# A change to a kernel

A Trainium2 kernel in raw Bass. Each change is traced through the code before it is run; then its result is given, and at the end why.

## The inputs

From the reference program:

~~~python
kernel_name = 'mk_conv_preact_d4_conv_nchw128_r4_88e4a0'
~~~

The reference program's inputs, by name, type and shape:

~~~text
x: float32 [16, 32, 32, 32]
L0_conv_router_w: float32 [128, 8]
L0_conv_w1: float32 [8, 128, 512]
L0_conv_w2: float32 [8, 256, 128]
L1_conv_w_om: float32 [27, 32, 3, 3]
L1_conv_b_om: float32 [27]
L1_conv_w: float32 [32, 32, 3, 3]
L1_conv_b: float32 [32]
L1_conv_gamma: float32 [32]
L1_conv_beta: float32 [32]
L1_conv_bn_mean: float32 [32]
L1_conv_bn_var: float32 [32]
L2_conv_W_enc: float32 [32, 256]
L2_conv_b_enc: float32 [256]
L2_conv_log_dt: float32 [256]
L2_conv_A_log_real: float32 [256, 4]
L2_conv_A_imag: float32 [256, 4]
L2_conv_C_real: float32 [256, 4]
L2_conv_C_imag: float32 [256, 4]
L2_conv_D: float32 [256]
L2_conv_W_glu: float32 [256, 512]
L2_conv_b_glu: float32 [512]
L2_conv_ln_gamma: float32 [256]
L2_conv_ln_beta: float32 [256]
L2_conv_W_dec: float32 [256, 32]
L2_conv_b_dec: float32 [32]
L3_conv_dw_w: float32 [32, 1, 7, 7]
L3_conv_dw_b: float32 [32]
L3_conv_ln_g: float32 [32]
L3_conv_ln_b: float32 [32]
L3_conv_w1: float32 [128, 32]
L3_conv_b1: float32 [128]
L3_conv_w2: float32 [32, 128]
L3_conv_b2: float32 [32]
L3_conv_ls: float32 [32]
~~~

## The kernel

This version passes the check below. Parts that the changes do not touch are left out, as marked.

~~~python
from contextlib import ExitStack
import numpy as np
import concourse.bass as bass
from concourse import mybir
B, C, H, W = 16, 32, 32, 32
P = 128
GI = P // C
NS = B // GI
HW = H * W
HALF = 512
EPS = 1e-5
PT = 2
NE = 8
HID = 256
TOK = (H // PT) * (W // PT)
D0 = C * PT * PT
KK = 9
OMC = 3 * GI * KK
PW = W + 2
TQ = 9
TROWS = TQ * P
TPARTS = (TQ + 1) // 2
TRING = 2
ROWS = ((0, 18), (18, 36))
# ... lines 25 to 32 stand in the diff
LM = 16
JJ = 4
UL = LM + HW + 4
K7 = 7
DRING = HALF // P
ALL = tuple(range(GI))
PASSES = ((0, (0,)), (0, (1,)), (0, (2, 3)), (1, ALL), (2, ALL), (3, ALL))
# ... lines 40 to 46 left out
    return sum(len(sums(i)) for i in range(s)) + m
# ... lines 48 to 50 left out
def nth_tile(s, t):
    return s * NT * GI + t
# ... lines 53 to 59 left out
def pieces(a):
    return ((0, 2), (2, NJ), (NJ, NT)) if a == 0 else ((0, NJ), (NJ, NT))
def part(a, h):
    return sum(len(pieces(i)) if i < SPLIT else 1 for i in range(a)) + h
def piece_from(a, j):
    return [h for h, (lo, hi) in enumerate(pieces(a)) if lo == j]
# ... lines 66 to 69 left out
FROWS = H // 2 + 6
def group_of(s):
    return min(s, FOLDED)
def halves(s):
# ... lines 74 to 80 left out
PW3 = W + K7 - 1
F32 = mybir.dt.float32
# ... lines 83 to 88 left out
    at, out = 0, {}
# ... lines 90 to 93 left out
PARAMS, NPARAM = columns([
# ... lines 95 to 100 left out
CONSTS, NCONST = columns([
# ... lines 102 to 104 left out
WEIGHTS, NWEIGHT = columns([
# ... lines 106 to 112 left out
class Banks:
    def __init__(self, full, free, plan):
        self.full, self.free = full, free
        self.where, count = {}, {}
        for name, bank in plan:
# ... lines 118 to 121 left out
    def vacant(self, eng, *name):
        b, k = self.where[name]
        eng.wait_ge(self.free[b], FROM + k)
# ... lines 125 to 127 left out
    def read(self, eng, *name):
        b, k = self.where[name]
        eng.wait_ge(self.free[b], FROM + k + 1)
class Chain:
    def __init__(self, eng, sem):
        self.eng, self.sem, self.n = eng, sem, 0
    def did(self, op):
        op.then_inc(self.sem, 1)
        self.n += 1
        return self.n
# ... lines 138 to 173 left out
        self.at = {}
    def next(self, banks):
        k = self.at.get(banks, 0)
        self.at[banks] = k + 1
# ... lines 178 to 285 left out
    for lo, hi, n in places:
        some, parts = parts[:n], parts[n:]
        total, at = sum(WEIGHT.get(x[0], 1) for x in some), 0
# ... lines 289 to 296 left out
def order(step):
# ... lines 298 to 300 left out
        at = parts.index(("l1_rows", 0))
# ... lines 302 to 314 left out
    def put(more, *places):
        nonlocal parts
        parts += spread(more, places if len(places) > 1 else [(*places[0], len(more))])
# ... lines 318 to 336 left out
    def layer3(s, lo, hi):
        put(order_l3(s), (lo, lo + .5, 1), (lo + .5, hi - 2.5, K7 * K7), (hi - 2, hi + .8, 7))
    if step in (1, 2):
        put([("l2_head", step - 1, 0)], (0, 1))
        put(sum(order_l2(step - 1, 0, 1), []), (3, 16))
        layer3(step - 1, 16, 31)
    if step == last:
        put([("l2_head", last - 1, 0)], (0, 1))
        put(sum(order_l2(last - 1, 0, 1), []), (1.2, 14))
        layer3(last - 1, 14, 22.2)
        put([("l2_head", last, 0)], (16.9, 17))
        put(order_l2(last, 0, TAIL)[0][:CUT], (23.1, 31.9))
    return [x[1:] for x in sorted(parts, key=lambda x: x[0])]
def build(nc, x, w1, w2, w_enc, params, consts, weights, places, out):
    x_v = x.rearrange("(s b) c h w -> (b c) s (h w)", s=NS)
    out_v = out.rearrange("(s b) c h w -> (b c) s (h w)", s=NS)
    table = nc.dram_tensor("corner_table", (2 * GI * TROWS, 2 * C), F32, kind="Internal").ap()
    corners = table
    gates = nc.dram_tensor("gate_of_token", (8 * NE, P), F32, kind="Internal").ap()
    with ExitStack() as ctx:
        def sb(name, shape, dt=F32):
            return ctx.enter_context(nc.sbuf_tensor(name, shape, dt))
        def sem(name):
            return ctx.enter_context(nc.semaphore(name))
        psum = [ctx.enter_context(nc.psum_tensor(f"bank{b}", [P, HALF], F32)) for b in range(8)]
        full = [sem(f"bank{b}_full") for b in range(8)]
        free = [sem(f"bank{b}_free") for b in range(8)]
        B0 = B1 = B2 = Banks(full, free, bank_plan())
# ... lines 365 to 370 left out
        def prm(name):
            a, b = PARAMS[name]
            return par[:, a:b]
# ... lines 374 to 379 left out
        ident = con("ident")
        w_om = wt("w_om").rearrange("p (k m) -> p k m", k=KK)
# ... lines 382 to 395 left out
        lg = sb("lg", [P, 8, NE])
        m1 = sb("m1", [P, 8])
        oh = sb("oh", [P, 8, NE])
        oh2 = sb("oh2", [P, 8, NE])
        gate = sb("gate", [P, 8, NE])
        he = sb("he", [P, 2, HALF])
        xg = sb("xg", [P, 2, HALF])
# ... lines 403 to 409 stand in the diff
        oms = [t[:, :, :, :].rearrange("p t k a -> p (t k a)")[:, 0:NT * OMC].rearrange("p (t m) -> p t m", t=NT)
               for t in cw]
        def om(a):
            return oms[1 if a < SPLIT else PASSES[a][0] % 2]
        def turned(a):
            return cw[1 if a < SPLIT else PASSES[a][0] % 2][0:8 * NE, :, :, :]\
                .rearrange("p t k a -> p (t k a)")[:, 0:P]
# ... lines 417 to 419 left out
        fl = sb("fl", [P, NT, 2 * NK])
        fi = fl[:, :, :].bitcast(I32)
        fr = sb("fr", [P, NT, 2 * NK])
        mk, mk1 = (xg[:, i, 0:NT * NK].rearrange("p (t k) -> p t k", t=NT) for i in range(2))
        idx = [sb(f"idx{i}", [P, NT, NK], U32) for i in range(2)]
        rowoff = sb("rowoff", [P, 1])
        tb = sb("tb", [P, TRING, 2, GI, 2 * C])
        gt = sb("gt", [P, GRING, KK, 4, C])
        sm = sb("sm", [P, SRING, 3 * P])
# ... lines 429 to 454 left out
        gflat = gt[:, :, :, :, :].rearrange("p g k a c -> p (g k a c)")
# ... lines 456 to 459 left out
        at = 2 * nv + NB2 * LM * C
# ... lines 461 to 468 left out
        for n in ("ea ar am ra zr zi hr hi t1 t2 t3 t4 wr wi er ei cr ci").split():
# ... lines 470 to 501 left out
        xpad_v = xpad[:, 0:PW * PW].rearrange("p (y x) -> p y x", y=PW)
        xp3_v = xp3[:, :].rearrange("p (y x) -> p y x", y=PW3)
        xp3_fv = xp3_f.rearrange("p (y x) -> p y x", y=FROWS)
        def window(s, t, n=None):
            if s >= FOLDED:
                return xp3_fv[:, t // K7:t // K7 + H // 2, t % K7:t % K7 + W]
            y0, rows_ = (0, H) if n is None else (n * (H // 2), H // 2)
            return xp3_v[:, y0 + t // K7:y0 + t // K7 + rows_, t % K7:t % K7 + W]
        names = """x0_in x_in par_in wts_in w_in0 w_in1 table_zero zeros_set exp_done a_inv eps_set s1_std
# ... lines 511 to 517 stand in the diff
        S = {n: sem(n) for n in names}
        first_out = sem("first_out")
        share_in = [sem(f"share_in{i}") for i in range(2)]
        table_out = [sem(f"table_out{t}") for t in range(TRING)]
        u_in = [sem(f"u_in{g}") for g in range(GI)]
        gathered = [sem(f"gathered{i}") for i in range(GRING)]
        block = ctx.enter_context(nc.Block())
        def rows(images):
            return slice(images[0] * C, (images[-1] + 1) * C)
        def span(a, halves):
            images = PASSES[a][1]
            lo, hi = pieces(a)[halves[0]][0], pieces(a)[halves[-1]][1]
            return halves[0], slice(lo, hi), slice(images[0] * KK, (images[-1] + 1) * KK)
        def summed_up(eng, s, n):
            if PE_TAPS[s]:
                B2.read(eng, "tap", s, n)
            else:
                eng.wait_ge(S["y3_ready"], sum(len(halves(i)) for i in range(s) if not PE_TAPS[i]) + n + 1)
# ... lines 536 to 549 left out
        def collect_patches(eng, a, images, halves_):
            for i in range(len(bunches(a))):
                B0.read(eng, "out", a, i)
# ... lines 553 to 568 left out
        def _(sp):
            sp.dma_start(X[:, 0], x_v[:, 0]).then_inc(S["x0_in"], 16)
            sp.dma_start(par[:, :], params).then_inc(S["par_in"], 16)
            sp.dma_start(cst[:, :], consts).then_inc(S["par_in"], 16)
            for started in u_in + table_out:
                sp.sem_inc(started, FROM)
            tables = table.rearrange("(h g q p) e -> h q p g e", h=2, g=GI, p=P)
# ... lines 576 to 582 stand in the diff
            def clear(tiles):
                for t in tiles:
                    sp.dma_start(tables[1, t], tb[:, 0, 0]).then_inc(S["table_zero"], 16)
                    sp.dma_start(tables[0, t][:, 1:GI], tb[:, 0, 0, 1:GI]).then_inc(S["table_zero"], 16)
            def l0_spread(s):
                if s:
                    B0.filled(sp, "out", last_pass(s - 1), len(bunches(last_pass(s - 1))) - 1)
# ... lines 590 to 592 left out
            def l0_gates(a):
                B0.read(sp, "turned", a)
# ... lines 595 to 618 left out
            def l1_rows(a):
                im = PASSES[a][1][0]
                for i, (lo, hi) in enumerate(ROWS):
                    sp.wait_ge(S["rows_ready"], 2 * (i + 1))
                    sp.dma_start(row_blocks[0, im][:, lo:hi], rows0[im * C:(im + 1) * C, lo:hi].rearrange("p j a c -> p j (a c)"))\
                      .then_inc(first_out, 16)
            def l1_table(a, t):
                s, images = PASSES[a]
                if a < SPLIT:
                    B0.read(sp, "table", a, t)
# ... lines 629 to 633 left out
                if t == 0 and s > 1:
                    sp.wait_ge(S["smp_ready"], FROM + (s - 1) * NT * GI)
                B0.read(sp, "table", a, t)
# ... lines 637 to 669 left out
        def _(pool):
# ... lines 671 to 679 left out
            def add(o, a, b, op=ALU.add):
# ... lines 681 to 707 left out
                ch.did(pool.tensor_scalar(q["hi"], q["wi"], 1.0 / k, None, ALU.mult))
# ... lines 709 to 718 left out
            ch.did(pool.tensor_scalar(q["hi"], a_im, -1.0, None, ALU.mult))
# ... lines 720 to 725 left out
            c_im = prm("c_imag").rearrange("p (d n) -> p d n", d=NB2)
# ... lines 727 to 729 left out
            while m < LM:
                eb = er.unsqueeze(3).to_broadcast([P, NB2, NST, m])
                ib = ei.unsqueeze(3).to_broadcast([P, NB2, NST, m])
                for d in range(NB2):
# ... lines 734 to 736 left out
                    add(vr[:, d, :, m:2 * m], v1[:, d, :, 0:m], v2[:, d, :, 0:m], ALU.subtract)
# ... lines 738 to 741 left out
                    add(vi[:, d, :, m:2 * m], v1[:, d, :, 0:m], v2[:, d, :, 0:m])
# ... lines 743 to 747 left out
            add(kr[:, 0], vr[:, :, 0], vr[:, :, 1])
            add(kr[:, 1], vr[:, :, 2], vr[:, :, 3])
            ch.wait()
            add(kr[:, 2], kr[:, 0], kr[:, 1])
            ch.wait()
            ch.did(pool.tensor_scalar(kr[:, 3], kr[:, 2], 2.0, None, ALU.mult))
            ch.wait()
            add(kr[:, 3, :, 0], kr[:, 3, :, 0], prm("d"))
            ch.wait()
            src, dst, sh = kr[:, 3], cum[:, 0], 1
            while sh < LM:
                ch.did(pool.tensor_copy(dst[:, :, 0:sh], src[:, :, 0:sh]))
                add(dst[:, :, sh:LM], src[:, :, sh:LM], src[:, :, 0:LM - sh])
                ch.wait()
                src, dst, sh = dst, cum[:, 1] if sh in (1, 4) else cum[:, 0], sh * 2
            b_enc = prm("b_enc")
            mul(cb15[:, :], src[:, :, LM - 1], b_enc)
            add(kr[:, 0], src, src[:, :, LM - 1:LM].to_broadcast([P, NB2, LM]), ALU.subtract)
            ch.wait()
            mul(cor[:, :, :], kr[:, 0], b_enc.unsqueeze(2).to_broadcast([P, NB2, LM]))
            enc_t = prm("w_enc_t").rearrange("p (d s) -> p d s", d=NB2)
            for d in range(NB2):
                mul(kw[:, d], enc_t[:, d].unsqueeze(1).to_broadcast([P, LM, C]),
                    kr[:, 3, d].unsqueeze(2).to_broadcast([P, LM, C]))
            ch.wait()
            pool.memset(q["t1"], 0.0).then_inc(S["s4_done"], 1)
            def sample(s, t):
                g, j, m = TILES[s][t]
                if s == 0:
                    a = [a for a in range(SPLIT) if g in PASSES[a][1]][0]
                    if g == PASSES[a][1][0] and piece_from(a, j):
                        pool.wait_ge(S["idx_ready"], part(a, piece_from(a, j)[0]) + 1)
                        if j == 0:
                            pool.wait_ge(first_out, 16 * (a * TQ + 2))
                elif t == 0:
                    pool.wait_ge(S["idx_ready"], part(last_pass(s), 0) + 1)
                if t == 0:
                    if s == 0:
                        pool.wait_ge(S["table_zero"], 16 * 2 * TQ)
                        for i in range(3):
                            B0.filled(pool, "turned_k", i)
                    else:
                        for i in range(TRING):
# ... lines 791 to 802 stand in the diff
            act.wait_ge(S["par_in"], 32)
            act.wait_ge(S["x0_in"], 16)
            for i in range(2):
                e = i * NE // 2
                half = slice(e, e + NE // 2)
                act.dma_start(w1_sb[:, half].rearrange("p e b m -> p (e b m)"),
                              w1[:, e * 4 * P:(e + NE // 2) * 4 * P]).then_inc(S[f"w_in{i}"], 16)
# ... lines 810 to 812 left out
            act.activation(dt_t[:, :], prm("log_dt"), ACT.Exp)
            act.activation(s4["ea"][:, :, :], prm("a_real").rearrange("p (d n) -> p d n", d=NB2), ACT.Exp)\
               .then_inc(S["exp_done"], 1)
            act.activation(hb_glu[:, :], prm("b_glu"), ACT.Copy, scale=0.5).then_inc(S["act_chain"], 1)
            act.wait_ge(S["act_chain"], 1)
            act.wait_ge(S["eps_set"], 1)
            act.activation(std[:, 0:1], prm("l1_var"), ACT.Sqrt, bias=epst[:, :]).then_inc(S["s1_std"], 1)
            def s4d():
                for i in range(2):
                    b = B0.bank("turned_k", i)
                    B0.filled(act, "turned_k", i)
                    act.activation(wk[:, 2 * i:2 * i + 2].rearrange("p t d m -> p (t d m)"), psum[b][:, :], ACT.Copy)\
                       .then_inc(free[b], 1)
                b = B0.bank("turned_k", 2)
                B0.filled(act, "turned_k", 2)
                act.activation(corr[:, :, :].rearrange("p d m -> p (d m)"), psum[b][0:LM, 0:NB2 * P], ACT.Copy)\
                   .then_inc(free[b], 1)
# ... lines 830 to 837 left out
            def l0_result(a, i):
                B0.filled(act, "out", a, i)
                w = len(bunches(a)[i]) * TOK
                act.activation(oT[i][:, 0:w], psum[2][:, 0:w], ACT.Copy).then_inc(free[2], 1)
            def l0_unit(a, u):
# ... lines 843 to 852 left out
                elif a and u == 0:
                    B0.filled(act, "om", a - 1, len(pieces(a - 1)) - 1)
                w = len(units(a)[u][0]) * TOK
                act.activation(he[:, u % 2, 0:w], psum[b][:, 0:w], ACT.Tanh, scale=0.5).then_inc(free[b], 1)
# ... lines 857 to 863 left out
            def l1_conv(a, halves):
                for n in halves:
                    b = B0.bank("omc", a, n)
                    B0.filled(act, "omc", a, n)
                    lo, hi = pieces(a)[n]
                    act.activation(omt[0:OMC, lo * P:hi * P], psum[b][0:OMC, 0:(hi - lo) * P], ACT.Copy)\
                       .then_inc(free[b], 1)
            def l1_table(a, t):
# ... lines 872 to 875 left out
                got = psum[b][:, :].rearrange("p (a i g c) -> p a i g c", a=2, i=2, g=GI)[:, :, 0:n]
                if a < SPLIT:
# ... lines 878 to 880 left out
                    op.then_inc(free[b], 1)
# ... lines 882 to 884 left out
                act.activation(to, got.rearrange("p a i g c -> p a (i g) c"), ACT.Copy).then_inc(free[b], 1)
            def l1_index(a, halves):
                h, ts_, ks = span(a, halves)
                act.wait_ge(S["om_ready"], part(a, h) + 1)
                act.activation(mk[:, ts_, ks], om(a)[:, ts_, 2 * NK + ks.start:2 * NK + ks.stop], ACT.Tanh, scale=0.5)\
                   .then_inc(S["mask_ready"], 1)
            def turn(s, t):
# ... lines 892 to 897 left out
                act.activation(st[:, place_in(s, m, g), :, j % NJ * P:(j % NJ + 1) * P],
                               psum[3][:, 0:3 * P].rearrange("p (k n) -> p k n", k=3), ACT.Copy).then_inc(free[3], 1)
            def dcn(s, m):
# ... lines 901 to 903 left out
                act.activation(psum[b][r, :], psum[b][r, :], ACT.Relu, bias=bi1[r, :], scale=sc1[r, :])\
                   .then_inc(S["relu_done"], 1)
            def l2_y(s, c, d):
# ... lines 907 to 910 left out
                act.activation(yg[:, c % 2, d], psum[b][:, :], ACT.Gelu_apprx_tanh,
                               bias=cb15[:, d:d + 1]).then_inc(free[b], 1)
            def l2_g(s, c, d):
# ... lines 914 to 917 left out
                act.activation(tg[:, d], psum[b][:, :], ACT.Tanh, scale=0.5,
                               bias=hb_glu[:, NB2 + d:NB2 + d + 1]).then_inc(free[b], 1)
                b = B2.bank("ga", s, c, d)
                B2.filled(act, "ga", s, c, d)
                act.activation(ae[:, d], psum[b][:, :], ACT.Identity, scale=0.5,
                               bias=hb_glu[:, d:d + 1]).then_inc(free[b], 1)
# ... lines 924 to 930 left out
            def l2_close(s, q):
# ... lines 932 to 936 left out
                act.activation(musq[r, :], psum[b][r, :], ACT.Square).then_inc(free[b], 1)
# ... lines 938 to 952 left out
            def l3_center(s):
# ... lines 954 to 956 left out
                for n in halves(s):
                    B2.filled(act, "sq3", s, n)
                    b = B2.bank("sq3", s, n)
                    act.activation(ysq_(s, n), psum[b][:, :], ACT.Ln, bias=epst[:, :]).then_inc(free[b], 1)
# ... lines 961 to 963 left out
            def l3_scale(s):
                for n in halves(s):
                    act.wait_ge(S["yz_ready"], nth(s, n) + 1)
                    act.activation(yc_(s, n), yc_(s, n), ACT.Identity, scale=prm("ln3_g"), bias=prm("ln3_b"))\
                       .then_inc(S["yn_ready"], 1)
            def l3_mlp(s, n):
                for g in range(GI):
# ... lines 971 to 974 left out
                    act.activation(hg_(s)[:, g], psum[b][:, :], ACT.Gelu_apprx_tanh, bias=prm("b1"))\
                       .then_inc(free[b], 1)
            def l3_add(s, n):
                b = B2.bank("mlp", s, n)
                B2.filled(act, "mlp", s, n)
                act.activation(t3_(s, n), psum[b][:, :], ACT.Identity, bias=b2ls[:, :], scale=prm("ls"))\
                   .then_inc(free[b], 1)
# ... lines 982 to 987 left out
        def _(dve):
            ch = Chain(dve, S["dve_chain"])
            for started in (S["smp_ready"], S["x2_added"]):
                dve.sem_inc(started, FROM)
            tt, ts, stt = dve.tensor_tensor, dve.tensor_scalar, dve.scalar_tensor_tensor
# ... lines 993 to 995 left out
            a_im = prm("a_imag").rearrange("p (d n) -> p d n", d=NB2)
            ch.did(ts(s4["ar"][:, :, :], s4["ea"][:, :, :], -1.0, None, ALU.mult))
            ch.did(tt(s4["am"][:, :, :], s4["ea"][:, :, :], s4["ea"][:, :, :], ALU.mult))
            ch.then(tt(s4["t1"][:, :, :], a_im, a_im, ALU.mult))
            ch.then(tt(s4["am"][:, :, :], s4["am"][:, :, :], s4["t1"][:, :, :], ALU.add))
# ... lines 1001 to 1003 left out
            ch.did(tt(sc1[:, :], sc1[:, :], prm("l1_gamma"), ALU.mult))
            ch.then(tt(bi1[:, :], prm("l1_b"), prm("l1_mean"), ALU.subtract))
            ch.then(stt(out=bi1[:, :], in0=bi1[:, :], scalar=sc1[:, 0:1], in1=prm("l1_beta"),
                        op0=ALU.mult, op1=ALU.add))
# ... lines 1008 to 1010 left out
            def decoder():
                w_dec = wt("w_dec").rearrange("p (d c) -> p d c", d=NB2)
                for d in range(NB2):
                    op = ts(wg2[:, d], w_dec[:, d], prm("ln2_g")[:, d:d + 1], None, ALU.mult)
# ... lines 1015 to 1019 left out
                tt(wdp[:, :, :], wg2[:, :, :],
                   psum[b][:, 0:C].unsqueeze(1).to_broadcast([P, NB2, C]), ALU.subtract).then_inc(free[b], 1)
                ch.did(tt(b2ls[:, :], prm("b2"), prm("ls"), ALU.mult))
                b = B0.bank("constant")
                B0.filled(dve, "constant")
                tt(dconst[:, :], psum[b][:, 0:1], prm("b_dec"), ALU.add).then_inc(free[b], 1)
                B0.read(dve, "colmean")
                B0.read(dve, "constant")
# ... lines 1028 to 1034 stand in the diff
                    ch.did(dve.bn_stats(bst[r, layer, h], X[r, s, h * HALF:(h + 1) * HALF]))
                ch.wait()
                dve.bn_aggr(mv[r, layer], bst[r, layer].rearrange("p a b -> p (a b)"))\
                   .then_inc(S[f"var_ready{layer}"], 1)
                dve.wait_ge(S[f"std_ready{layer}"], n)
                ch.then(dve.reciprocal(rs[r, layer:layer + 1], std[r, layer:layer + 1]))
                return mv[r, layer, 0:1], rs[r, layer:layer + 1]
            def l0_head(s):
                mean, r = norm(s, 0, s + 1)
                grid = X[:, s].rearrange("p (h a w b) -> p a b h w", h=H // PT, a=PT, b=PT)
                for dy in range(PT):
                    ts(patches[:, dy].rearrange("p b (h w) -> p b h w", h=H // PT), grid[:, dy], mean, r,
                       ALU.subtract, ALU.mult).then_inc(S["xn0_ready"], 1)
            def l0_route(s):
# ... lines 1049 to 1051 left out
                def over(v):
                    return v[:, :].unsqueeze(2).to_broadcast([P, 8, NE])
                tt(lg[:, :, :], logit, over(m1), ALU.subtract).then_inc(free[2], 1)
                B0.read(dve, "router", s)
                rank = con("rank").unsqueeze(1).to_broadcast([P, 8, NE])
                def first_max(o, src):
                    ch.then(dve.tensor_reduce(m1[:, :], src, AX.X, ALU.max))
                    ch.then(tt(o, src, over(m1), ALU.is_equal))
                    ch.then(tt(o, o, rank, ALU.mult))
                    ch.then(dve.tensor_reduce(m1[:, :], o, AX.X, ALU.max))
                    ch.then(tt(o, o, over(m1), ALU.is_equal))
                ch.then(ts(gate[:, :, :], lg[:, :, :], 1.0, None, ALU.mult))
# ... lines 1064 to 1066 left out
                ch.then(stt(out=gate[:, :, :], in0=oh[:, :, :], scalar=-1e30, in1=gate[:, :, :],
                            op0=ALU.mult, op1=ALU.add))
                first_max(oh2[:, :, :], gate[:, :, :])
                ch.then(tt(oh[:, :, :], oh[:, :, :], oh2[:, :, :], ALU.add))
                dve.wait_ge(S["exp_ready"], s + 1)
                ch.then(tt(gate[:, :, :], lg[:, :, :], oh[:, :, :], ALU.mult))
                ch.then(dve.tensor_reduce(m1[:, :], gate[:, :, :], AX.X, ALU.add))
                ch.then(dve.reciprocal(m1[:, :], m1[:, :]))
                stt(out=gate[:, :, :], in0=gate[:, :, :], scalar=0.5, in1=over(m1),
                    op0=ALU.mult, op1=ALU.mult).then_inc(S["gate_ready"], 1)
            def l0_gates(a):
                b = B0.bank("turned", a)
                B0.filled(dve, "turned", a)
                ts(turned(a), psum[b][0:8 * NE, 0:P], 1.0, None, ALU.mult).then_inc(free[b], 1)
            def l0_gated(a):
                l0_share(a, 0)
            def l0_share(a, i):
# ... lines 1084 to 1086 left out
                tt(xg[:, i % 2, 0:w], tokens(xpf, images), share(a, i)[:, 0:w], ALU.mult).then_inc(S["patch_ready"], 1)
            def l0_unit(a, u):
# ... lines 1089 to 1093 left out
                B0.read(dve, "gate", a, u)
                stt(out=he[:, u % 2, 0:w], in0=he[:, u % 2, 0:w], scalar=1.0, in1=psum[b][:, 0:w],
                    op0=ALU.add, op1=ALU.mult).then_inc(free[b], 1)
                if u % 2 and u + 1 < len(units(a)):
                    l0_share(a, u // 2 + 1)
            def l0_tail(a):
                s, images = PASSES[a]
                r = rows(images)
                xv = X[r, s].rearrange("p (h a w b) -> p h a b w", a=PT, b=PT, w=W // PT)
                dve.wait_ge(S["o_in"], sum(len(PASSES[i][1]) for i in range(a + 1)) * PT * PT * 16)
                for dy in range(PT):
                    xd = xv[:, :, dy].rearrange("p h b w -> p b h w")
                    ch.did(tt(xd, xd, patches[r, dy].rearrange("p b (h w) -> p b h w", h=H // PT), ALU.add))
                ch.wait()
            def l1_norm(a):
# ... lines 1109 to 1111 left out
                ts(xpad_v[r, 1:H + 1, 1:W + 1], X[r, s].rearrange("p (h w) -> p h w", w=W), mean, rstd,
                   ALU.subtract, ALU.mult).then_inc(S["xpad_ready"], 1)
            def own(a, t, many):
                if a >= SPLIT:
                    return t
                images = PASSES[a][1]
                return t.rearrange("p t (v k) -> p t v k", v=many)[:, :, :, images[0] * KK:(images[-1] + 1) * KK]
            def l1_rows(a):
                dve.wait_ge(S["xpad_ready"], a + 1)
                r = rows(PASSES[a][1])
                for lo, hi in ROWS:
                    for side in range(2):
                        at = side * PW
# ... lines 1125 to 1147 stand in the diff
                ch.then(tt(lo, lo, fr_, ALU.subtract))
                ch.then(ts(lo, lo, float(H), None, ALU.min))
                ch.did(tt(fr_, pos, lo, ALU.subtract))
                ch.then(stt(out=mk1[:, at, ks], in0=y, scalar=float(PW), in1=x, op0=ALU.mult, op1=ALU.add))
                row = con("image_row").unsqueeze(1).to_broadcast([P, at.stop - at.start, NK])[:, :, ks]
                op = stt(out=idx[PASSES[a][0] % 2][:, at, ks], in0=mk1[:, at, ks], scalar=rowoff[:, 0:1], in1=row,
                         op0=ALU.add, op1=ALU.add)
                op.then_inc(S["idx_ready"], 1)
                dve.wait_ge(S["idx_ready"], part(a, h) + 1)
                if part(a, h) >= part(SPLIT, 0) - 1:
                    ch.did(ts(rowoff[:, :], rowoff[:, :], -1.0, float(GI * TROWS), ALU.mult, ALU.add))
            def l1_share(a, halves):
                h, at, ks = span(a, halves)
                dve.wait_ge(S["mask_ready"], part(a, h) + 1)
                m, m1_ = mk[:, at, ks], mk1[:, at, ks]
                c4 = cw[PASSES[a][0] % 2][:, at, ks]
                ch.then(ts(m1_, m, 0.5, 0.5, ALU.mult, ALU.add))
                fy, fx = fr[:, at, ks], fr[:, at, NK + ks.start:NK + ks.stop]
                ch.then(tt(m, m1_, fy, ALU.mult))
                ch.did(tt(c4[:, :, :, 3], m, fx, ALU.mult))
                ch.then(tt(m1_, m1_, m, ALU.subtract))
                ch.did(tt(c4[:, :, :, 1], m, c4[:, :, :, 3], ALU.subtract))
                ch.then(tt(c4[:, :, :, 2], m1_, fx, ALU.mult))
# ... lines 1171 to 1178 stand in the diff
                if j % NJ == 0 and g == images[0]:
                    some = cw[s % 2][:, n * NJ:(n + 1) * NJ, images[0] * KK:(images[-1] + 1) * KK]
                    ch.then(ts(psum[4][:, 0:NJ * w].rearrange("p (t k) -> p t k", t=NJ),
                               some.rearrange("p t k a -> p t (k a)"), 1.0, None, ALU.mult))
                at = (j % NJ * len(images) + images.index(g)) * KK * 4
                share = psum[4][:, at:at + 4 * KK]
                ch.then(tt(rows, rows, share.unsqueeze(2).to_broadcast([P, 4 * KK, C]), ALU.mult))
                for ks in (slice(0, 5), slice(5, KK)):
                    ch.did(tt(gt[:, i, ks, 0:2], gt[:, i, ks, 0:2], gt[:, i, ks, 2:4], ALU.add))
                ch.wait()
                if t >= SRING:
                    B1.filled(dve, "sampled", s, t - SRING)
                elif s:
                    B1.filled(dve, "sampled", s - 1, NT * GI + t - SRING)
                tt(sm[:, nth_tile(s, t) % SRING, 0:KK * C].rearrange("p (k c) -> p k c", k=KK), gt[:, i, :, 0], gt[:, i, :, 1],
                   ALU.add).then_inc(S["smp_ready"], 1)
            def dcn(s, m):
                images, n = sums(s)[m]
                r = rows(images)
                dve.wait_ge(S["relu_done"], summed(s, m) + 1)
                xh = X[r, s, n * HALF:(n + 1) * HALF]
                b = B1.bank("dcn", s, m)
                tt(xh, xh, psum[b][r, :], ALU.add).then_inc(free[b], 1)
            def l2_head(s, i):
# ... lines 1203 to 1205 left out
                B1.read(dve, "dcn", s, n)
# ... lines 1207 to 1210 left out
                ts(xn2(s)[r, :], X[r, s], mean, rstd, ALU.subtract, ALU.mult).then_inc(S["u_ready"], 1)
            def l2_g(s, c, d):
                B2.read(dve, "ga", s, c, d)
                stt(out=tg[:, d], in0=tg[:, d], scalar=1.0, in1=ae[:, d], op0=ALU.add, op1=ALU.mult)\
                    .then_inc(S["glu_done"], 1)
            def l2_z(s, c, d):
# ... lines 1217 to 1224 left out
                stt(out=rb[:, slot(s, c), d], in0=psum[b][:, :], scalar=prm("b_enc")[:, d:d + 1], in1=tg[:, d],
                    op0=ALU.add, op1=ALU.add).then_inc(free[b], 1)
            def l2_var(s, q):
# ... lines 1228 to 1230 left out
                B2.read(dve, "mu", s, q)
                tt(var2[r, :], psum[b][r, :], musq[r, :], ALU.subtract).then_inc(free[b], 1)
            def l2_end(s, q):
# ... lines 1234 to 1238 left out
                tt(musq[r, :], psum[b][r, :], var2[r, :], ALU.mult).then_inc(free[b], 1)
                B2.read(dve, "dec", s, q)
                xh = X[r, s, n * HALF:(n + 1) * HALF]
                stt(out=xh, in0=musq[r, :], scalar=dconst[r, 0:1], in1=xh, op0=ALU.add, op1=ALU.add)\
                    .then_inc(S["x2_added"], 1)
            def l3_head(s):
# ... lines 1245 to 1248 left out
                ts(xp3_v[r, pd:pd + H, pd:pd + W], X[r, at].rearrange("p (h w) -> p h w", w=W), mean, rstd,
                   ALU.subtract, ALU.mult).then_inc(S["xp3_ready"], 1)
# ... lines 1251 to 1255 left out
            def tap(s, t):
                win = window(s, t)
                weight = prm("dw")[:, t:t + 1]
                a = t % 2
                y = ya_(s)[:, a].rearrange("p (h w) -> p h w", w=W)
                if t == 0:
                    op = ts(y, win, weight, prm("dw_b"), ALU.mult, ALU.add)
                elif t == 1:
                    op = ts(y, win, weight, None, ALU.mult)
                else:
                    ch.wait(last[a])
                    op = stt(out=y, in0=win, scalar=weight, in1=y, op0=ALU.mult, op1=ALU.add)
                last[a] = ch.did(op)
            def l3_sum(s):
                y = ya_(s)
                ch.wait()
                if not PE_TAPS[s]:
                    for n in halves(s):
                        h = slice(n * HALF, (n + 1) * HALF)
                        tt(y[:, 0, h], y[:, 0, h], y[:, 1, h], ALU.add).then_inc(S["y3_ready"], 1)
                    return
                ch.then(tt(y[:, 0], y[:, 0], y[:, 1], ALU.add))
                for n in halves(s):
                    h = slice(n * HALF, (n + 1) * HALF)
                    B2.filled(dve, "tap", s, n)
                    b = B2.bank("tap", s, n)
                    tt(y[:, 0, h], y[:, 0, h], psum[b][:, :], ALU.add).then_inc(free[b], 1)
            def l3_center(s):
                for n in halves(s):
                    h = slice(n * HALF, (n + 1) * HALF)
# ... lines 1286 to 1288 left out
                    tt(yc_(s, n), ya_(s)[:, 0, h], psum[b][:, :], ALU.subtract).then_inc(free[b], 1)
            def l3_scale(s):
                for n in halves(s):
                    dve.wait_ge(S["rstd3_ready"], nth(s, n) + 1)
                    B2.read(dve, "mu3", s, n)
                    tt(yc_(s, n), yc_(s, n), ysq_(s, n), ALU.mult).then_inc(S["yz_ready"], 1)
            def l3_add(s, n):
                B2.read(dve, "mlp", s, n)
# ... lines 1297 to 1301 left out
                tt(xh, xh, t3_(s, n), ALU.add).then_inc(S["x3_ready"], 1)
# ... lines 1303 to 1305 left out
                          l2_end=l2_end, l3_head=l3_head, tap=tap, l3_sum=l3_sum, l3_center=l3_center,
                          l3_scale=l3_scale, l3_add=l3_add), end=ch.restart)
        @block.tensor
        def _(pe):
            mm = pe.matmul
            for started in full + free + [S["diag_used"]]:
                pe.sem_inc(started, FROM)
# ... lines 1313 to 1318 stand in the diff
                b = B0.bank("colmean")
                B0.vacant(pe, "colmean")
                for d in range(NB2):
                    op = mm(psum[b][:, 0:C], con("mean256")[:, 0:1].to_broadcast([P, P]), wg2[:, d], start=d == 0,
                            stop=d == NB2 - 1)
                op.then_inc(full[b], 1)
                b = B0.bank("constant")
                B0.vacant(pe, "constant")
                for d in range(NB2):
                    for g in range(GI):
                        op = mm(psum[b][g * C:(g + 1) * C, 0:1], w_dec[:, d], prm("ln2_b")[:, d:d + 1], start=d == 0,
                                stop=d == NB2 - 1)
                op.then_inc(full[b], 1)
            def s4d():
                pe.wait_ge(S["s4_done"], 1)
                for t in range(JJ):
# ... lines 1335 to 1337 left out
                    for d in range(NB2):
                        op = pe.transpose(psum[b][:, (t % 2 * NB2 + d) * P:(t % 2 * NB2 + d + 1) * P],
                                          kw[:, d, t * JJ:(t + 1) * JJ].rearrange("p j s -> p (j s)"), ident)
# ... lines 1341 to 1344 left out
                for d in range(NB2):
                    op = pe.transpose(psum[b][0:LM, d * P:(d + 1) * P], cor[:, d], ident)
                op.then_inc(full[b], 1)
            def l0_route(s):
                pe.wait_ge(S["xp_in"], (s + 1) * GI * PT * PT * 16)
                B0.vacant(pe, "router", s)
                for t in range(8):
                    op = mm(psum[2][:, t * NE:(t + 1) * NE], xp[:, t // 2, t % 2 * P:(t % 2 + 1) * P],
                            prm("router"), start=True, stop=True)
                op.then_inc(full[2], 1)
            def l0_gates(a):
# ... lines 1356 to 1358 left out
                pe.transpose(psum[b][0:8 * NE, 0:P], gate[:, :, :].rearrange("p t e -> p (t e)"), ident)\
                  .then_inc(full[b], 1)
            def l0_h(a, u):
# ... lines 1362 to 1367 left out
                mm(psum[b][:, 0:w], w1_sb[:, e, 2 + h], tokens(xpf, images), start=True, stop=True).then_inc(full[b], 1)
# ... lines 1369 to 1371 left out
                mm(psum[b][:, 0:w], w1_sb[:, e, h], xg[:, u // 2 % 2, 0:w], start=True, stop=True).then_inc(full[b], 1)
            def l0_out(a, u):
                images, e, h = units(a)[u]
                w = len(images) * TOK
                B0.read(pe, "value", a, u)
# ... lines 1377 to 1379 left out
                mm(psum[2][:, 0:w], w2_sb[:, e, h], he[:, u % 2, 0:w], start=first, stop=last)\
                    .then_inc(full[2] if last else S["he_used"], 1)
            def l1_table(a, t):
                pe.wait_ge(S["xpad_ready"], a + 1)
                B0.vacant(pe, "table", a, t)
                b = B0.bank("table", a, t)
                for side in range(2):
                    for q in tiles_of(t):
                        at, to = q * P + side * PW, (side * 2 + q % 2) * P
                        op = pe.transpose(psum[b][:, to:to + P], xpad[:, at:at + P], ident)
                op.then_inc(full[b], 1)
            def l1_conv(a, halves):
                pe.wait_ge(S["xpad_ready"], a + 1)
                for n in halves:
                    B0.vacant(pe, "omc", a, n)
                    b = B0.bank("omc", a, n)
                    lo, hi = pieces(a)[n]
# ... lines 1397 to 1403 stand in the diff
                    B0.read(pe, "omc", a, n)
                    B0.vacant(pe, "om", a, n)
                    b = B0.bank("om", a, n)
                    lo, hi = pieces(a)[n]
                    for t in range(hi - lo):
                        at = (lo + t) * P
                        op = pe.transpose(psum[b][:, t * OMC:(t + 1) * OMC], omt[0:OMC, at:at + P],
                                          ident[0:OMC, 0:OMC])
                    op.then_inc(full[b], 1)
            def turn(s, t):
                pe.wait_ge(S["smp_ready"], FROM + s * NT * GI + t + 1)
                B1.vacant(pe, "sampled", s, t)
                for k in range(3):
                    op = pe.transpose(psum[3][:, k * P:(k + 1) * P], sm[:, nth_tile(s, t) % SRING, k * P:(k + 1) * P], ident)
                op.then_inc(full[3], 1)
            def dcn(s, m):
# ... lines 1420 to 1422 left out
                for t in range(last_tile(s, m) - len(images) + 1, last_tile(s, m) + 1):
                    B1.read(pe, "sampled", s, t)
                for k in range(3):
                    for g in images:
                        op = mm(psum[b][g * C:(g + 1) * C, :], w_dcn[:, k], st[:, place_in(s, m, g), k], start=k == 0,
                                stop=k == 2)
                op.then_inc(full[b], 1)
            def l2_y(s, c, d):
# ... lines 1431 to 1435 left out
                for t in range(JJ):
                    at = LM + n * HALF - JJ * t
                    op = mm(psum[b][:, :], wk[:, t, d], u4[:, g, at:at + HALF], start=t == 0,
                            stop=t == JJ - 1 and n > 0)
                if n == 0:
                    op = mm(psum[b][:, 0:LM], corr[:, d], ident[0:LM, 0:LM], start=False, stop=True)
                op.then_inc(full[b], 1)
            def l2_g(s, c, d):
                B2.read(pe, "y", s, c, NB2 - 1)
                B2.read(pe, "y", s, c, 0)
                for kind, col in (("gb", DM), ("ga", 0)):
                    name = (kind, s, c, d)
                    B2.vacant(pe, *name)
                    for k in range(NB2):
                        op = mm(psum[B2.bank(*name)][:, :], w_glu[:, k, col + d * P:col + (d + 1) * P],
                                yg[:, c % 2, k], start=k == 0, stop=k == NB2 - 1)
                    op.then_inc(full[B2.bank(*name)], 1)
            def l2_z(s, c, d):
# ... lines 1454 to 1456 left out
                r, at = slice(d * C, (d + 1) * C), LM + d + n * HALF
                mm(psum[b][:, :], wenc[r, d * P:(d + 1) * P], u4[r, g, at:at + HALF], start=True, stop=True)\
                    .then_inc(full[b], 1)
            def l2_close(s, q):
                cs = closing(s, q)
                pe.wait_ge(S["sq_ready"], (s * 8 + cs[-1] + 1) * NB2)
                B2.read(pe, "z", s, cs[-1], NB2 - 1)
# ... lines 1464 to 1473 left out
            def pe_tap(s, t):
                many = PE_TAPS[s]
                i = t - (K7 * K7 - many)
                if i == 0:
# ... lines 1478 to 1481 left out
                    for n in halves(s):
                        B2.vacant(pe, "tap", s, n)
                pe.wait_ge(S["diag_ready"], sum(PE_TAPS[:s]) + i + 1)
                for n in halves(s):
                    op = mm(psum[B2.bank("tap", s, n)][:, :], diag_(s)[:, i % DRING], window(s, t, n),
# ... lines 1487 to 1491 left out
            def l3_sum(s):
                for n in halves(s):
# ... lines 1494 to 1496 left out
                    mm(psum[b][:, :], con("mean32"), ya_(s)[:, 0, n * HALF:(n + 1) * HALF], start=True, stop=True)\
                        .then_inc(full[b], 1)
            def l3_center(s):
                for n in halves(s):
# ... lines 1501 to 1503 left out
                    mm(psum[b][:, :], con("mean32"), ysq_(s, n), start=True, stop=True).then_inc(full[b], 1)
            def l3_mlp(s, n):
                pe.wait_ge(S["yn_ready"], nth(s, n) + 1)
                for g in range(GI):
                    b = B2.bank("hid", s, n, g)
                    B2.vacant(pe, "hid", s, n, g)
                    r = slice(g * C, (g + 1) * C)
                    mm(psum[b][:, :], w1_3[r, g], yc_(s, n)[r, :], start=True, stop=True).then_inc(full[b], 1)
                b = B2.bank("mlp", s, n)
                B2.vacant(pe, "mlp", s, n)
                for g in range(GI - 3, GI):
                    B2.read(pe, "hid", s, n, g)
                for g in range(GI):
                    op = mm(psum[b][g * C:(g + 1) * C, :], wt("w2_3"), hg_(s)[:, g], start=True, stop=True)
# ... lines 1518 to 1527 left out
def shape_constants():
    c = np.zeros((P, NCONST), np.float32)
    def put(name, a):
        lo, hi = CONSTS[name]
        c[:, lo:hi] = a.reshape(P, hi - lo)
    put("ident", np.eye(P, dtype=np.float32))
    put("image_row", np.broadcast_to(np.repeat(np.arange(GI) * TROWS, KK).astype(np.float32), (P, GI * KK)))
    put("mean32", np.kron(np.eye(GI), np.full((C, C), 1.0 / C)).astype(np.float32))
    put("mean256", np.full((P, C), 1.0 / DM, np.float32))
# ... lines 1537 to 1547 stand in the diff
    def patch(w, axis):
        w = np.moveaxis(w, axis, 0)
        w = w.reshape((C, PT, PT) + w.shape[1:])
        w = np.moveaxis(w, 0, 2)
        return np.moveaxis(w.reshape((D0,) + w.shape[3:]), 0, axis)
    w1 = patch(f[L0 + "w1"], 1).transpose(1, 0, 2).reshape(P, NE * 4 * P)
    w2 = patch(f[L0 + "w2"], 2).reshape(NE, 2, P, D0).transpose(2, 0, 1, 3).reshape(P, NE * 2 * P)
    params = np.zeros((P, NPARAM), np.float32)
    def put(name, v):
        lo, hi = PARAMS[name]
        params[:, lo:hi] = v.reshape(P, hi - lo)
    def by_image(v):
        return np.concatenate([v.reshape(C, -1)] * GI, axis=0)
    def by_state(v):
        return v.reshape(NB2, P, -1).transpose(1, 0, 2)
    for name, src in (("l1_b", L1 + "b"), ("l1_gamma", L1 + "gamma"), ("l1_beta", L1 + "beta"),
# ... lines 1564 to 1566 left out
        put(name, by_image(f[src]))
    put("b1", f[L3 + "b1"])
    for name, src in (("b_enc", "b_enc"), ("log_dt", "log_dt"), ("a_real", "A_log_real"), ("a_imag", "A_imag"),
                      ("c_real", "C_real"), ("c_imag", "C_imag"), ("d", "D"), ("ln2_g", "ln_gamma"),
                      ("ln2_b", "ln_beta")):
        put(name, by_state(f[L2 + src]))
    put("b_glu", f[L2 + "b_glu"].reshape(2 * NB2, P).T)
# ... lines 1574 to 1580 stand in the diff
        lo, hi = WEIGHTS[name]
        weights[:, lo:hi] = v.reshape(P, hi - lo)
    w_om = np.zeros((GI, C, KK, 3, GI, KK), np.float32)
    per = np.stack([f[L1 + "w_om"][k] for k in kinds]).reshape(3, KK, C, KK)
    for g in range(GI):
        w_om[g, :, :, :, g] = per.transpose(2, 3, 0, 1)
    put_w("w_om", w_om)
    w_dcn = np.zeros((3 * P, C), np.float32)
    w_dcn[:KK * C] = f[L1 + "w"].reshape(C, C, KK).transpose(2, 1, 0).reshape(KK * C, C)
    put_w("w_dcn", w_dcn.reshape(3, P, C).transpose(1, 0, 2))
    put_w("w_glu", f[L2 + "W_glu"].reshape(NB2, P, 2 * DM).transpose(1, 0, 2))
    w_dec = f[L2 + "W_dec"].reshape(NB2, P, C).transpose(1, 0, 2)
    put_w("w_dec", w_dec)
    w1_3 = np.zeros((GI, C, GI, P), np.float32)
# ... lines 1595 to 1598 left out
    w_enc = np.zeros((P, DM), np.float32)
    for d in range(NB2):
        w_enc[d * C:(d + 1) * C] = f[L2 + "W_enc"]
    return {"x": f["x"], "w1": w1, "w2": w2, "w_enc": w_enc, "params": params,
            "consts": shape_constants(), "weights": weights, "places": tap_places()}
def kernel(**inputs):
# ... lines 1605 to 1607 left out
    arrays = {k: np.ascontiguousarray(v) for k, v in lay_out(inputs).items()}
    args = [nc.dram_tensor(name, a.shape, mybir.dt.from_np(a.dtype), kind="ExternalInput").ap()
            for name, a in arrays.items()]
    out = nc.dram_tensor("out", (B, C, H, W), F32, kind="ExternalOutput").ap()
# ... lines 1612 to 1614 left out
~~~

## The check

Each version is built for the chip and then run in the instruction-level simulator with its race detector on. The run must end, and the outputs must be finite and agree with the reference within bounds. A version can fail by a data race, a semaphore race, a deadlock, NaN or inf, wrong values, a read of memory that it has not written, or a refusal by the build. The simulator fills memory that was never written with NaN and refuses most reads of bytes that still belong to an earlier tile. The race detector takes semaphore waits and drains, with what follows from them, as order. Queue order serves between TensorE's matmuls and transposes, except in the row-tile case below; on another engine it does not order a compute instruction's write after an earlier compute instruction's read, whatever the distance. It also counts as data races, when nothing orders them, two engines on one PSUM bank and 32-partition quadrant, reads included; two matmuls from different row tiles of one tiling mode into one bank and quadrant; and two Pool instructions in which different Q7 cores both read or both write the same 16 partitions, the cores being counted from each operand's start partition. A wait on an engine's compute instruction covers its earlier compute instructions. Most reads of SBUF or PSUM bytes last written under another tensor's name are refused, padding included.

## Change 1, to the kernel above

~~~diff
--- before.py
+++ after.py
@@ -25,8 +25,8 @@
 PADLEN = 1200
 NT = HW // P
 NJ = HALF // P
-GRING = 3
-SRING = 5
+GRING = 4
+SRING = 4
 DM = 256
 NB2 = DM // P
 NST = 4
@@ -403,7 +403,7 @@
         xn0 = xg[:, :, :].rearrange("p i n -> p (i n)")
         patches = xn0[:, :].rearrange("p (a b n) -> p a b n", a=PT, b=PT)
         xpad = sb("xpad", [P, PADLEN])
-        bb = sb("bb", [P, NT, OMC])
+        bb = sb("bb", [P, OMC])
         NK = GI * KK
         NXY = 2 * NK
         cw = [sb(f"cw{i}", [P, NT, NK, 4]) for i in range(2)]
@@ -511,7 +511,7 @@
             s4_done wg_done k_there dec_there
             var_ready0 var_ready1 var_ready2 var_ready3 std_ready0 std_ready1 std_ready2 std_ready3
             xn0_ready xp_in o_in max_ready exp_ready gate_ready gate_out patch_ready he_used
-            xpad_ready rows_ready om_ready mask_ready idx_ready smp_ready relu_done
+            places_ready xpad_ready rows_ready om_ready mask_ready idx_ready smp_ready relu_done
             u_ready glu_done sq_ready ln2_ready rstd2_ready x2_added
             xp3_ready y3_ready diag_ready diag_used ysq_ready rstd3_ready yz_ready yn_ready x3_ready fold_in x_fold_in out_done
             dve_chain act_chain pool_chain held""".split()
@@ -576,7 +576,7 @@
             row_blocks = table.rearrange("(h g j p) e -> h g p j e", h=2, g=GI, p=C)
             def loads():
                 sp.dma_start(wts[:, :], weights).then_inc(S["wts_in"], 16)
-                sp.dma_start(bb[:, :, :].rearrange("p t m -> p (t m)"), places).then_inc(S["wts_in"], 16)
+                sp.dma_start(bb[:, :], places).then_inc(S["wts_in"], 16)
                 sp.dma_start(wenc[:, :], w_enc).then_inc(S["wts_in"], 16)
                 sp.dma_start(X[:, 1:NS], x_v[:, 1:NS]).then_inc(S["x_in"], 16)
                 sp.wait_ge(S["zeros_set"], 1)
@@ -791,12 +791,11 @@
                             pool.wait_ge(table_out[i], FROM + s * 16 * tiles_in(i))
                 if s or t >= GRING:
                     pool.wait_ge(S["smp_ready"], FROM + s * NT * GI + t - GRING + 1)
-                i = nth_tile(s, t) % GRING
                 for k in range(KK):
                     pool.indirect_dma_start(
-                        gt[:, i, k].rearrange("p a c -> p (a c)"), None, corners,
+                        gt[:, t % GRING, k].rearrange("p a c -> p (a c)"), None, corners,
                         bass.IndirectOffsetOnAxis(ap=idx[s % 2][:, j, g * KK + k:g * KK + k + 1], axis=0),
-                    ).then_inc(gathered[i], 16)
+                    ).then_inc(gathered[t % GRING], 16)
             run(pool, dict(sample=sample))
         @block.scalar
         def _(act):
@@ -1028,7 +1027,7 @@
             def load_conv():
                 dve.wait_ge(S["wts_in"], 48)
                 dve.wait_ge(S["x_in"], 16)
-                ch.did(tt(bb[:, :, :], bb[:, :, :], prm("b_om").unsqueeze(1).to_broadcast([P, NT, OMC]), ALU.add))
+                tt(bb[:, :], bb[:, :], prm("b_om"), ALU.add).then_inc(S["places_ready"], 1)
             def norm(s, layer, n, images=ALL):
                 r = rows(images)
                 for h in range(2):
@@ -1125,23 +1124,25 @@
                         dve.transpose(rows0[r, lo:hi, side], xpad[r, at + lo * C:at + hi * C].rearrange("p (j c) -> p j c", c=C))\
                            .then_inc(S["rows_ready"], 1)
             def l1_om(a, halves):
-                h, tt_, ks = span(a, halves)
+                h, at, ks = span(a, halves)
                 for n in halves:
                     B0.filled(dve, "om", a, n)
                     b = B0.bank("om", a, n)
                     lo, hi = pieces(a)[n]
                     got = psum[b][:, 0:(hi - lo) * OMC].rearrange("p (t m) -> p t m", t=hi - lo)
-                    tt(own(a, om(a)[:, lo:hi], 3), own(a, got, 3), own(a, bb[:, lo:hi], 3), ALU.add).then_inc(free[b], 1)
-                for n in halves:
-                    B0.read(dve, "om", a, n)
-                pos = own(a, om(a)[:, tt_, 0:NXY], 2)
-                ts(pos, pos, 0.0, float(H + 1), ALU.max, ALU.min).then_inc(S["om_ready"], 1)
+                    mask = slice(2 * NK + ks.start, 2 * NK + ks.stop)
+                    op = ts(om(a)[:, lo:hi, mask], got[:, :, mask], 1.0, None, ALU.mult)
+                    if n == halves[-1]:
+                        op.then_inc(S["om_ready"], 1)
+                    ts(own(a, om(a)[:, lo:hi, 0:NXY], 2), own(a, got[:, :, 0:NXY], 2), 0.0, float(H + 1), ALU.max, ALU.min)\
+                        .then_inc(free[b], 1)
             def l1_index(a, halves):
                 h, at, ks = span(a, halves)
                 pos = own(a, om(a)[:, at, 0:NXY], 2)
                 lo, fr_, lo_i = (own(a, t[:, at], 2) for t in (fl, fr, fi))
                 y, x = fl[:, at, ks], fl[:, at, NK + ks.start:NK + ks.stop]
-                dve.wait_ge(S["om_ready"], part(a, h) + 1)
+                for n in halves:
+                    B0.read(dve, "om", a, n)
                 ch.then(dve.tensor_copy(lo_i, pos))
                 ch.then(dve.tensor_copy(lo, lo_i))
                 ch.then(tt(fr_, lo, pos, ALU.is_gt))
@@ -1171,8 +1172,8 @@
                 ch.then(tt(c4[:, :, :, 0], m1_, c4[:, :, :, 2], ALU.subtract))
             def sample(s, t):
                 g, j, m = TILES[s][t]
-                i = nth_tile(s, t) % GRING
-                dve.wait_ge(gathered[i], (nth_tile(s, t) // GRING + 1) * 16 * KK)
+                i = t % GRING
+                dve.wait_ge(gathered[i], (s * (NT * GI // GRING) + t // GRING + 1) * 16 * KK)
                 rows = gt[:, i].rearrange("p k a c -> p (k a) c")
                 images, n = sums(s)[m]
                 w = len(images) * KK * 4
@@ -1313,6 +1314,7 @@
             pe.wait_ge(S["par_in"], 32)
             def load_conv():
                 pe.wait_ge(S["wts_in"], 48)
+                pe.wait_ge(S["places_ready"], 1)
             def decoder():
                 w_dec = wt("w_dec").rearrange("p (d c) -> p d c", d=NB2)
                 pe.wait_ge(S["wg_done"], 1)
@@ -1397,7 +1399,12 @@
                     for k in range(KK):
                         y0, y1 = lo * (P // W) + k // 3, hi * (P // W) + k // 3
                         op = mm(psum[b][0:OMC, 0:(hi - lo) * P], w_om[:, k],
-                                xpad_v[:, y0:y1, k % 3:k % 3 + W], start=k == 0, stop=k == KK - 1)
+                                xpad_v[:, y0:y1, k % 3:k % 3 + W], start=k == 0, stop=False)
+                    y0, y1 = lo * (P // W), hi * (P // W)
+                    mm(psum[b][0:OMC, 0:(hi - lo) * P], bb[:, :],
+                       ident[:, y0:y1].unsqueeze(2).to_broadcast([P, y1 - y0, W]), start=False, stop=False)
+                    op = mm(psum[b][0:OMC, 0:(hi - lo) * P], bb[:, :],
+                            ident[:, C:C + W].unsqueeze(1).to_broadcast([P, y1 - y0, W]), start=False, stop=True)
                     op.then_inc(full[b], 1)
             def l1_om(a, halves):
                 for n in halves:
@@ -1537,11 +1544,11 @@
     put("rank", np.broadcast_to(np.arange(NE, 0, -1).astype(np.float32), (P, NE)))
     return c
 def tap_places():
-    base = np.zeros((P, NT, 3, GI, KK), np.float32)
-    p, t, k = np.arange(P)[:, None, None], np.arange(NT)[None, :, None], np.arange(KK)[None, None, :]
-    base[:, :, 0] = (t * (P // W) + p // W + k // 3)[:, :, None]
-    base[:, :, 1] = (p % W + k % 3 + 0 * t)[:, :, None]
-    return base.reshape(P, NT * OMC)
+    base = np.zeros((GI, C, 3, GI, KK), np.float32)
+    at, k = np.arange(C)[:, None], np.arange(KK)[None, :]
+    base[0, :, 0] = (at + k // 3)[:, None]
+    base[1, :, 1] = (at + k % 3)[:, None]
+    return base.reshape(P, OMC)
 def lay_out(a):
     f = {n: np.asarray(v) for n, v in a.items()}
     L0, L1, L2, L3 = (f"L{i}_conv_" for i in range(4))
@@ -1574,7 +1581,7 @@
     put("w_enc_t", f[L2 + "W_enc"].T.reshape(NB2, P, C).transpose(1, 0, 2))
     kinds = [list(range(0, 2 * KK, 2)), list(range(1, 2 * KK, 2)), list(range(2 * KK, 3 * KK))]
     b_om = np.stack([f[L1 + "b_om"][k] for k in kinds])
-    put("b_om", np.broadcast_to(b_om[:, None], (3, GI, KK)).reshape(1, OMC).repeat(P, 0))
+    put("b_om", np.concatenate([np.broadcast_to(b_om[:, None], (3, GI, KK)).reshape(1, OMC).repeat(C, 0), np.zeros((P - C, OMC))]))
     put("router", patch(f[L0 + "router_w"], 0))
     weights = np.zeros((P, NWEIGHT), np.float32)
     def put_w(name, v):
~~~

### Trace

1. Hunks in order.
 - `GRING` 3→4, `SRING` 5→4: buffers `gt`, `sm`, and the semaphore list `gathered`.
 - `bb` shrinks from `[P, NT, OMC]` to `[P, OMC]`.
 - New semaphore `places_ready`; the DMA of `places` into the smaller `bb`.
 - Pool `sample`: slot is now `t % GRING`.
 - DVE `load_conv`: adds `b_om` into `bb`, increments `places_ready`.
 - DVE `l1_om`: a mask copy and a clamp straight from PSUM; `om_ready` moves to the last mask copy, `free[b]` to the clamp.
 - DVE `l1_index`: waits on `B0.read(... "om" ...)` in place of `om_ready`.
 - DVE `sample`: new slot and new `gathered` count.
 - PE `load_conv`: waits on `places_ready`.
 - PE `l1_conv`: two more matmuls per piece.
 - Host: `tap_places` and `b_om` laid out anew.

2. Do the ring indices agree? NT = 1024/128 = 8, GI = 4, so a step has 32 tiles. `nth_tile(s,t)` = 32s + t, and 32 mod 4 = 0, so `t % 4` is the same slot on Pool and DVE. The wait is `(s * 8 + t // 4 + 1) * 144`. At s=0, t=0: 144. At s=0, t=5: slot 1, 288. At s=1, t=0: (8+1)·144 = 1296, after 8 earlier fills of slot 0 at 144 each plus its own. At s=3, t=31: (24+7+1)·144 = 4608, the 32nd fill of slot 3. Each fill adds 9·16 = 144. Counts agree.

3. Can Pool overwrite a slot in use? For t=4, s=0 it waits for `smp_ready` at FROM+1, which is sample 0's last read of slot 0. At s=1, t=0: FROM + 32 − 3 = FROM+29, sample 28, slot 0. Two fills of one slot are therefore never in flight together on its semaphore, which matters because the Trainium skill's DMA page warns that a shared count can be met early by a later DMA. The first four gathers are free of that wait, and slot 3 now begins unguarded by it; the overlay through `gflat` is guarded at t=0 by `B0.filled(pool, "turned_k", i)` for i = 0..2. The overlay's remaining lines are left out.

4. `sm` with four slots: at t=4 DVE waits for `B1.filled(dve, "sampled", s, 0)`; at s=1, t=0, for tile 28 of step 0, and slot 32 mod 4 = 0 = 28 mod 4. PE reads `nth_tile % SRING`, the same slot. Could the shorter ring lock up? PE `turn(t-4)` needs `smp_ready` of t−4 and bank 3 vacant. None of the printed waits of that turn needs sample t. The relative placing of `turn` in the order is partly left out.

5. Space: `gt` gains 9·4·32·4 = 4608 B, `sm` loses 384·4 = 1536 B, `bb` loses 7·108·4 = 3024 B. Net is +48 B per partition. The total cannot be formed from the printed lines. Two added semaphores are few beside the 256 on the core, of which some are reserved.

6. Who writes `bb` before PE reads it? Host `places` is (4,32,3,4,9) → (128,108), matching `bb[:, :]`. DVE waits `wts_in` 48, the full count of three DMAs, adds `prm("b_om")` of 108 columns, and increments `places_ready`. PE `load_conv` waits for it at 1. Does that wait close a cycle? DVE `load_conv` waits for SP's `wts_in` and `x_in` alone, both issued at the head of `loads()`. A cycle would need an earlier DVE item to wait on a later PE item; the printed lines show none.

7. Are the values right? `b_om` has 32 filled rows and 96 zero rows. The first matmul selects row y of `bb`: for piece (2,4), y0..y1 = 8..16, width 8·32 = 256 = 2·128 columns. Row y gives y + k//3 + bias for kind 0, the bias alone for kinds 1 and 2. The second selects rows 32 + x through `ident[:, C:C+W]`: x + k%3 for kind 1 and zero elsewhere, without bias. Sum: y position, x position and mask logit each with the bias once. The old base was t·4 + p//32 + k//3 and p%32 + k%3; pixel t·128+p has those y and x. Last piece (4,8): rows 16..32, 512 columns, one bank exactly.

8. Accumulation: k=0 has `start=True`, the other eight taps and the first added matmul neither flag, the last `stop=True`, and `full[b]` is attached to that last one. The PSUM page of the Trainium skill says matmuls without the first flag add where the bit is set, and the first tap covers exactly the same 108 rows and columns. Moving operands are SBUF fp32 with zero steps, at most 512 wide; `ident` came with `par_in` 32, waited on by PE. Both operands span 128 partitions, so there is one row tile.

9. `l1_om` by hand, a=0, halves (0,): `ks` = 0..9, mask = 72..81. The copy reads PSUM columns 72..81 of tiles 0..1 and writes the same columns of `om(0)`. The clamp reads columns 0..9 and 36..45 through `own(..., 2)` and writes those of `om`. For a ≥ SPLIT the mask is 72..108 and the clamp 0..72. Each instruction has one PSUM tensor input and constant scalars, legal on VectorE, writing SBUF.

10. Is the bank released too soon? `free[b]` rides on the clamp, issued after the mask copy; a wait on an engine's compute instruction covers its earlier compute instructions. Is `om_ready` too early? ACT reads only mask columns, all written by the copy carrying the increment or by earlier copies. The clamp may run beside ACT's Tanh, but it writes columns below 72 and ACT reads from 72 up: disjoint bytes. One increment per call remains, so `part(a, h) + 1` still holds.

11. `l1_index` reads `pos` after `B0.read` for every half, which is the clamp's own increment. The removed `om_ready` wait guarded the old in-place clamp; the new wait covers the writer of those bytes. `l1_share` still waits `mask_ready` and follows `idx_ready` before `c4` overlays `om` from pass SPLIT on. No gap there.

12. Weighing: no printed line yields a fault. The riskiest new access is PE reading `bb` in the added matmuls, closed by `pe.wait_ge(S["places_ready"], 1)`; next is the clamp running beside ACT's mask read, closed by disjoint columns. Residual doubt lies in the 48 bytes, in overlays and in ordering lines left out. The forecast is a pass.

Verdict before the run: it passes the check (chance of passing: 81 in 100).

### Result

The version passed the check. It also gave the right result on a Trainium2 chip.

## Why change 1 passed

A near version failed with a data race:

~~~text
PsumBankConflict: PSUM bank conflict (core 0): PE WRITE(bank5) and the earlier PE WRITE(bank5) both use PSUM bank 5, partitions 0-31, and nothing orders them: the earlier instruction is PE instruction #77 and engine PE is only synchronized with PE instructions through #57. PSUM collision: two Tensor Engine matmuls from different row tiles (stationary operands at SBUF partitions 0 and 32, tiling mode 32x128) write the same PSUM bank quadrant (partitions 0-107 and 0-107) without ordering. The PE array runs different row tiles of one tiling mode concurrently; on trn2 this is NRT error 1004 (PSUM_COLLISION) at 4 or more fp32 columns per matmul and silently wrong sums at 1-2 columns.
[cut]
~~~

From that version to this one:

~~~diff
--- before.py
+++ after.py
@@ -404,5 +404,5 @@
         patches = xn0[:, :].rearrange("p (a b n) -> p a b n", a=PT, b=PT)
         xpad = sb("xpad", [P, PADLEN])
-        bb = sb("bb", [2 * C, OMC])
+        bb = sb("bb", [P, OMC])
         NK = GI * KK
         NXY = 2 * NK
@@ -1028,5 +1028,5 @@
                 dve.wait_ge(S["wts_in"], 48)
                 dve.wait_ge(S["x_in"], 16)
-                tt(bb[:, :], bb[:, :], prm("b_om")[0:2 * C], ALU.add).then_inc(S["places_ready"], 1)
+                tt(bb[:, :], bb[:, :], prm("b_om"), ALU.add).then_inc(S["places_ready"], 1)
             def norm(s, layer, n, images=ALL):
                 r = rows(images)
@@ -1402,8 +1402,8 @@
                                 xpad_v[:, y0:y1, k % 3:k % 3 + W], start=k == 0, stop=False)
                     y0, y1 = lo * (P // W), hi * (P // W)
-                    mm(psum[b][0:OMC, 0:(hi - lo) * P], bb[0:C],
-                       ident[0:C, y0:y1].unsqueeze(2).to_broadcast([C, y1 - y0, W]), start=False, stop=False)
-                    op = mm(psum[b][0:OMC, 0:(hi - lo) * P], bb[C:2 * C],
-                            ident[C:2 * C, C:C + W].unsqueeze(1).to_broadcast([C, y1 - y0, W]), start=False, stop=True)
+                    mm(psum[b][0:OMC, 0:(hi - lo) * P], bb[:, :],
+                       ident[:, y0:y1].unsqueeze(2).to_broadcast([P, y1 - y0, W]), start=False, stop=False)
+                    op = mm(psum[b][0:OMC, 0:(hi - lo) * P], bb[:, :],
+                            ident[:, C:C + W].unsqueeze(1).to_broadcast([P, y1 - y0, W]), start=False, stop=True)
                     op.then_inc(full[b], 1)
             def l1_om(a, halves):
@@ -1545,9 +1545,9 @@
     return c
 def tap_places():
-    base = np.zeros((2, C, 3, GI, KK), np.float32)
+    base = np.zeros((GI, C, 3, GI, KK), np.float32)
     at, k = np.arange(C)[:, None], np.arange(KK)[None, :]
     base[0, :, 0] = (at + k // 3)[:, None]
     base[1, :, 1] = (at + k % 3)[:, None]
-    return base.reshape(2 * C, OMC)
+    return base.reshape(P, OMC)
 def lay_out(a):
     f = {n: np.asarray(v) for n, v in a.items()}
~~~

The easiest place to break was the pair of matmuls added to `l1_conv`. Both write the same bank, partitions 0-107, inside the accumulation group that the nine taps open. Here both use `bb[:, :]` as stationary operand and a `[P, ...]` view of `ident` as moving operand, so each contracts all 128 partitions and occupies the whole row extent of the array. No two row tiles exist, and queue order between TensorE instructions is enough.

The near version used `bb[0:C]` and `bb[C:2 * C]` with `ident[0:C, ...]` and `ident[C:2 * C, ...]`: 32 rows each, at partitions 0 and 32. Its message names exactly that: "stationary operands at SBUF partitions 0 and 32, tiling mode 32x128", both writing bank 5 unordered. The rule stands in the message and in the Trainium skill's PSUM page: different row tiles of one mode may not write one bank and quadrant at the same time.

The full height costs only zero rows. `tap_places` fills `base[0]` and `base[1]` and leaves the other two blocks zero; `b_om` is zero beyond its first C rows. The selectors pick row y below 32 and row 32 + x, so the values match the old base plus the bias.

The trace in hindsight. The forecast was right. Step 8 decided it: "Both operands span 128 partitions, so there is one row tile", though it did not dwell on the danger behind that line, and step 12 ranked PE's read of `bb`, closed by `places_ready`, as the riskiest access instead.

Recounted: `gathered` semaphore counts 144, 288, 1296 and 4608; space 4608 − 1536 − 3024 = 48 bytes; matmul widths 256 and 512.

Steps 3, 4, 5 and 6 leaned on left-out overlays, ordering and totals; the pass settles the overlay, slot-order, space and cycle doubts for the simulator, and the correct result on the chip supports it there.

To carry over. When matmuls are added to an accumulation group in one PSUM bank, check the start partition and height of each stationary operand: 32-row operands at partitions 0 and 32 are different row tiles that queue order does not separate, while 128-row operands are not.
